# A change to a kernel

A Trainium2 kernel in raw Bass. Each change is traced through the code before it is run; then its result is given, and at the end why.

## The inputs

From the reference program:

~~~python
kernel_name = 'mk_gps_d1_gnn_r8_2c2545'
~~~

The reference program's inputs, by name, type and shape:

~~~text
x: float32 [6250, 256]
src: int32 [106250]
dst: int32 [106250]
L0_gnn_W0_0: float32 [256, 512]
L0_gnn_b0_0: float32 [512]
L0_gnn_W1_0: float32 [256, 512]
L0_gnn_b1_0: float32 [512]
L0_gnn_W0_1: float32 [512, 256]
L0_gnn_b0_1: float32 [256]
L0_gnn_W1_1: float32 [512, 256]
L0_gnn_b1_1: float32 [256]
L0_mix_Wq: float32 [256, 256]
L0_mix_bq: float32 [256]
L0_mix_Wk: float32 [256, 256]
L0_mix_bk: float32 [256]
L0_mix_Wv: float32 [256, 256]
L0_mix_bv: float32 [256]
L0_mix_Wfc: float32 [256, 256]
L0_mix_bfc: float32 [256]
L0_ffn_Wg: float32 [256, 8]
L0_ffn_bg: float32 [8]
L0_ffn_bias: float32 [8]
L0_ffn_W1: float32 [8, 256, 512]
L0_ffn_b1: float32 [8, 512]
L0_ffn_W2: float32 [8, 512, 256]
L0_ffn_b2: float32 [8, 256]
~~~

## The kernel

This version passes the check below. Parts that the changes do not touch are left out, as marked.

~~~python
import concourse.bass as bass
from concourse import mybir
from contextlib import ExitStack
F32, F16, I32 = mybir.dt.float32, mybir.dt.float16, mybir.dt.int32
U32, BF16 = mybir.dt.uint32, mybir.dt.bfloat16
ALU, ACT, AX = mybir.AluOpType, mybir.ActivationFunctionType, mybir.AxisListType
RADD = bass.bass_isa.ReduceOp.add
P = 128
N, D, F, EXPERTS, HEADS = 6250, 256, 512, 8, 8
EDGES = 106250
T = -(-N // P)
LAST = N - (T - 1) * P
# ... lines 13 to 16 left out
CAP = 20
WIN = P * CAP
U = T + 1
PACK = 7
# ... lines 21 to 30 left out
NBLK = (2 * N + EXPERTS * (BLK - 1)) // BLK
REG = -(-(N + BLK) // BLK) * BLK
# ... lines 33 to 37 left out
def gps_layer(nc, io):
    ctx = ExitStack()
    with ctx:
# ... lines 41 to 43 left out
        def sem(name):
            return ctx.enter_context(nc.semaphore(name))
# ... lines 46 to 51 left out
        xT_dram = nc.dram_tensor("xT_dram", [T * P, D], F32).ap()
# ... lines 53 to 57 left out
        class Words:
# ... lines 59 to 64 left out
            def f32(self, n):
                self.at += n
                assert self.at <= T * D, self.at
                return R3[:, self.at - n:self.at]
            def f16(self, n):
                n = -(-n // 2)
                self.at += n
                assert self.at <= T * D, self.at
                return R3h[:, 2 * (self.at - n):2 * self.at]
        wr = Words()
        NK, NG = PACK * CAP, T // PACK
        eD = wr.i32(E)
        wS, wD = wr.i32(T * CAP), wr.i32(T * CAP)
        uI, tI, sI, dI = (wr.i32(NK) for _ in range(4))
        uF, tF, badF, ownF, movF = (wr.f32(NK) for _ in range(5))
        key1 = wr.f16(T * CAP)
        key2, val2, low2k = (wr.f16(T * CAP * 2).rearrange("p (c k) -> p c k", k=2) for _ in range(3))
        within = wr.f32(T * CAP)
        at_pairs = wr.at
        same = wr.f16(PACK * CAP * CAP)
        ahead = wr.f16(PACK * CAP * CAP)
        wr.at = at_pairs
        below = wr.f16(T * NS)
        sampI = wr.i32(NS)
        sampF = wr.f16(NS)
        cntS = wr.f16(U)
        cntF = wr.f32(T)
        wr.at = at_pairs
        cover = wr.f16(T * TC)
# ... lines 94 to 96 left out
        iotaU = sb("iotaU", [P, U], F16)
# ... lines 98 to 124 left out
        stats = sb("stats", [P, 6])
        iota8 = sb("iota8", [P, 8])
        zeros32 = sb("zeros32", [P, D])
# ... lines 128 to 134 left out
        mv = sb("mv", [P, 2])
        rstd = sb("rstd", [P, 1])
# ... lines 137 to 152 left out
        banks = [ctx.enter_context(nc.psum_tensor(f"bank{i}", [P, 512], F32)) for i in range(8)]
        bank0h = banks[0][:, :].bitcast(F16)
        class Space:
            def __init__(self, at=0):
                self.at = at
            def f32(self, *shape):
                n = 1
                for s in shape:
                    n *= s
                ap = big[:, self.at:self.at + n]
                self.at += n
                assert self.at <= BIG, self.at
                return ap
            def f16(self, *shape):
                n = 1
                for s in shape:
                    n *= s
                ap = bigh[:, 2 * self.at:2 * self.at + n]
                self.at += -(-n // 2)
                assert self.at <= BIG, self.at
                return ap
            def i32(self, *shape):
                n = 1
                for s in shape:
                    n *= s
                ap = bigi[:, self.at:self.at + n]
                self.at += n
                assert self.at <= BIG, self.at
                return ap
# ... lines 182 to 188 stand in the diff
        base = [sp1.f16(U) for _ in range(2)]
        prod = sp1.f16(CAP * U)
        held = sp1.f32(CAP)
        rank2 = sp1.f16(CAP * 2).rearrange("p (c k) -> p c k", k=2)
        A12 = sp1.f16(2 * T * U).rearrange("p (k n) -> p k n", k=2)
        xs = sp1.f32(D + 1)
        xlo = sp1.f32(D)
# ... lines 196 to 203 stand in the diff
        sp2 = Space(at_T + 1024)
        WfT, Rs = (sp2.f32(2 * D).rearrange("p (k n) -> p k n", k=2) for _ in range(2))
        bqc = sp1.f32(2)
        rows = sp1.f32(9 * D).rearrange("p (r n) -> p r n", r=9)
        BK, BV, BFC, B01, B11, SV, SK, ZB, SPARE = range(9)
        sp3b = Space()
        OT = [sp3b.f16(P * QB).rearrange("p (m b) -> p m b", b=QB) for _ in range(Q)]
        OU = [sp3b.f16(P * QB).rearrange("p (m b) -> p m b", b=QB) for _ in range(Q)]
        Ab = [sp3b.f16(QB * P) for _ in range(Q)]
        aggr = sp3b.f32(2 * D)
        aggc = sp3b.f32(D)
        aggn = sp3b.f32(D)
        xres = sp3b.f32(D)
        x2n = sp3b.f32(D)
        x2s, x2m, x2r = sp3b.f32(6), sp3b.f32(2), sp3b.f32(1)
        first_row = sp3b.at
        xrow = [sp3b.f16(2 * D) for _ in range(2)]
        xtg = sp3b.f16(2 * D)
        pick = [sp3b.f32(2 * 8).rearrange("p (k n) -> p k n", k=2) for _ in range(2)]
        oneh = [sp3b.f16(8) for _ in range(2)]
        seen = sp3b.f16(8)
        at8 = sp3b.f32(8)
        at16 = sp3b.f32(2 * 8).rearrange("p (k n) -> p k n", k=2)
        slot2 = [sp3b.i32(2) for _ in range(2)]
# ... lines 228 to 231 left out
        gpart = sp3b.f16(2 * 24).bitcast(BF16).rearrange("p (k g n) -> p k g n", k=2, g=3)
        spo = Space(sp3b.at)
        oX = spo.f16(2 * D)
        oA = spo.f32(2 * D)
        oN = spo.f32(2 * D)
        oSel = spo.f16(P)
        oB = spo.f32(P)
        oM = spo.f32(P)
        oa, ob, ow = (spo.i32(1) for _ in range(3))
        obf, oc, od, oe = (spo.f32(1) for _ in range(4))
# ... lines 242 to 244 left out
        oHt, oHl = spd.f16(U), spd.f16(P)
        degT = spd.f32(P)
        spa = Space(spo.at)
        acc = [spa.f16(P * QB).rearrange("p (m b) -> p m b", b=QB) for _ in range(2)]
        sp4 = Space()
        hhi4, hlo4 = (sp4.f16(4 * W * P).rearrange("p (f n) -> p f n", f=4) for _ in range(2))
        h4 = [sp4.f32(4 * P) for _ in range(4)]
        WcP = [sp4.f16(4 * 2 * D).rearrange("p (f n) -> p f n", f=4) for _ in range(2)]
        xT4 = [sp4.f32(W * D) for _ in range(2)]
# ... lines 254 to 256 left out
        wout = sp4.f16(8 * F)
# ... lines 258 to 263 left out
        xb5 = [sp5.f16(2 * 2 * D).rearrange("p (j n) -> p j n", j=2) for _ in range(2)]
        xt5 = [sp5.f16(4 * BLK).rearrange("p (c n) -> p c n", c=4) for _ in range(2)]
        h32 = [sp5.f32(4 * BLK) for _ in range(2)]
        hhi, hlo = ([sp5.f16(4 * BLK) for _ in range(2)] for _ in range(2))
        y5 = [sp5.f32(2 * D) for _ in range(2)]
        gy = [sp5.f32(2 * D).rearrange("p (k n) -> p k n", k=2) for _ in range(RING)]
        o5 = [sp5.f32(D) for _ in range(4)]
# ... lines 271 to 275 left out
        cntf, nbf, endf, dltf = (sp6.f32(8) for _ in range(4))
# ... lines 277 to 280 left out
        expf, rowf, row2 = (sp6.f32(NBLK) for _ in range(3))
# ... lines 282 to 290 left out
        lraw = spt.f32(8)
        grows = spt.f32(3 * 8).rearrange("p (r n) -> p r n", r=3)
        lasting = spt.at
        tri = spt.f32(8 * 8).rearrange("p (a b) -> p a b", a=8)
        iotab = spt.f32(NBLK)
        base8 = spt.f32(8)
        lower, ones16 = spt.f16(P), spt.f16(P)
        assert spt.at <= BIG
        for s in (sp3b, spo, sp5, sp6):
            assert s.at <= TOP, (s.at, TOP)
        for s in (sp1, sp4):
            assert s.at <= lasting, (s.at, lasting)
        assert spo.at + EXPERTS * D <= TOP, (spo.at, TOP)
        bankh = [b[:, :].bitcast(F16) for b in banks]
        def w1(e, part, k, f):
            return RW[:, bass.ds(e * (8 * F) + (part * 2 * F + k * F + f * P), P)]
        def w2(e, part, f):
            return RW[:, bass.ds(e * (8 * F) + ((2 + part) * 2 * F + f * D), D)]
        s_const = sem("s_const")
# ... lines 310 to 316 stand in the diff
        s_win = sem("s_win")
        s_window = [sem(f"s_window{i}") for i in range(3)]
        s_oh = sem("s_oh")
        s_val = sem("s_val")
        s_before = sem("s_before")
        s_base = sem("s_base")
        s_rank = sem("s_rank")
        s_filed = sem("s_filed")
        s_table = sem("s_table")
        s_rev = sem("s_rev")
        s_mrg = sem("s_mrg")
        s_stat = sem("s_stat")
        s_std = sem("s_std")
        s_xn = sem("s_xn")
        s_xhi = sem("s_xhi")
        s_xl = sem("s_xl")
        s_xlo = sem("s_xlo")
        s_xt = sem("s_xt")
        s_xtc = sem("s_xtc")
# ... lines 336 to 348 left out
        s_oj = [sem(f"s_oj{i}") for i in range(2)]
        s_ox = [sem(f"s_ox{i}") for i in range(2)]
        s_oy = [sem(f"s_oy{i}") for i in range(2)]
        s_os = [sem(f"s_os{i}") for i in range(2)]
        s_ol = [sem(f"s_ol{i}") for i in range(2)]
        s_o1 = [sem(f"s_o1{i}") for i in range(2)]
        s_o2 = [sem(f"s_o2{i}") for i in range(2)]
        s_o3 = [sem(f"s_o3{i}") for i in range(2)]
        s_o4 = [sem(f"s_o4{i}") for i in range(2)]
        s_o5v = [sem(f"s_o5{i}") for i in range(2)]
        s_o6 = [sem(f"s_o6{i}") for i in range(2)]
        s_oo = [sem(f"s_oo{i}") for i in range(2)]
        s_bl = [sem(f"s_bl{i}") for i in range(2)]
        s_ab = [sem(f"s_ab{i}") for i in range(2)]
        s_ap = [sem(f"s_ap{i}") for i in range(2)]
        s_ag = [sem(f"s_ag{i}") for i in range(2)]
        s_an = [sem(f"s_an{i}") for i in range(2)]
        s_at = sem("s_at")
        s_ac = sem("s_ac")
# ... lines 368 to 374 stand in the diff
        s_sc2 = sem("s_sc2")
        s_ch = sem("s_ch")
        s_cl = sem("s_cl")
        s_hp = sem("s_hp")
        s_hr = sem("s_hr")
        s_hl = sem("s_hl")
        s_yp = sem("s_yp")
        s_yh = sem("s_yh")
        s_zc = sem("s_zc")
        s_yl = sem("s_yl")
        s_wl = sem("s_wl")
        s_wq = sem("s_wq")
        s_wr = sem("s_wr")
        s_wt = sem("s_wt")
        s_wc = sem("s_wc")
        s_wh = sem("s_wh")
        s_wo = sem("s_wo")
        s_wst = sem("s_wst")
# ... lines 393 to 418 left out
        s_tx = sem("s_tx")
        s_xc = sem("s_xc")
        s_up = sem("s_up")
        s_ua = sem("s_ua")
        s_us = sem("s_us")
        s_dp = sem("s_dp")
        s_da = sem("s_da")
        s_yst = [sem(f"s_yst{i}") for i in range(2)]
        s_gy = [sem(f"s_gy{i}") for i in range(RING)]
        s_oc = sem("s_oc")
        s_o5 = [sem(f"s_o5_{i}") for i in range(4)]
        block = ctx.enter_context(nc.Block())
        @block.sync
        def _(sp):
            sp.wait_ge(s_blank, 1)
            zrows = zeros32[:, :].bitcast(F16).rearrange("p (a c) -> p a c", a=1).to_broadcast([P, 2, 2 * D])
            v = io["dst"][0:(P - 1) * E].rearrange("(p c) -> p c", c=E)
            sp.dma_start(eD[0:112, 0:E], v[0:112, :]).then_inc(s_edges, 16)
# ... lines 437 to 445 stand in the diff
                r = sp.value_load(winI[0:1, t:t + 1], min_val=0, max_val=EDGES - WIN)
                for end, arr in (("src", wS), ("dst", wD)):
# ... lines 448 to 454 stand in the diff
                sp.dma_start(dst, io[name].rearrange("(k p) n -> p k n", p=P)).then_inc(s_w, 16)
            for name, r in (("L0_mix_bk", BK), ("L0_mix_bv", BV), ("L0_mix_bfc", BFC),
                            ("L0_gnn_b0_1", B01), ("L0_gnn_b1_1", B11)):
                sp.dma_start(rows[0:1, r, :], io[name].rearrange("(a n) -> a n", a=1)).then_inc(s_w, 16)
# ... lines 459 to 476 stand in the diff
                rows4 = xT_dram[g * (W * P):(g + 1) * (W * P), :] if isinstance(g, int) else \
                    xT_dram[bass.ds(g * (W * P), W * P), :]
# ... lines 479 to 485 stand in the diff
                for par in range(2):
                    sp.wait_ge(s_yp, k * (2 * W) + par * W)
                    load4(2 * k + par, par)
            sp.wait_ge(s_yp, T - W)
            load4(T // W - 1, 0)
            sp.wait_ge(s_yp, W + T)
            sp.wait_ge(s_wst, 16 * EXPERTS)
            sp.wait_ge(s_yl, 1 + T)
            sp.wait_ge(s_zc, 3 + T)
            sp.dma_start(graw, io["L0_ffn_Wg"].rearrange("(k p) n -> p k n", p=P)).then_inc(s_gl, 16)
            for r, name in enumerate(("L0_ffn_bg", "L0_ffn_bias")):
                sp.dma_start(grows[0:1, r, :], io[name].rearrange("(a n) -> a n", a=1)).then_inc(s_wg, 16)
            sp.dma_start(xres, io["x"][0:P, :]).then_inc(s_xr, 16)
            sp.dma_start(b2b.rearrange("p e n -> p (e n)"),
                         io["L0_ffn_b2"].rearrange("(a e) n -> a (e n)", a=1).to_broadcast([P, EXPERTS * D]))\
              .then_inc(s_b2, 16)
            with sp.Fori(1, T - 1) as t:
                sp.wait_ge(s_xrf, t + 1)
                sp.dma_start(xres, io["x"][bass.ds(t * P, P), :]).then_inc(s_xr, 16)
            sp.wait_ge(s_xrf, T)
            sp.dma_start(xres[0:LAST, :], io["x"][(T - 1) * P:N, :]).then_inc(s_xr, 16)
# ... lines 507 to 528 left out
            with sp.Fori(2, NBLK // 2) as k:
# ... lines 530 to 534 left out
            for t in range(T):
                nrow = P if t < T - 1 else LAST
                sp.wait_ge(s_oc, t + 1)
                sp.dma_start(io["out"][t * P:t * P + nrow, :], o5[t % 4][0:nrow, :]).then_inc(s_o5[t % 4], 16)
# ... lines 539 to 541 left out
        def _(pool):
# ... lines 543 to 545 left out
            nc.gpsimd.iota(iotaU[:, :], [[1, U]], base=0, channel_multiplier=0, **allow)
# ... lines 547 to 563 left out
            nc.gpsimd.memset(zeros32[:, :], 0.0)
# ... lines 565 to 596 left out
            def overflow(L):
                if L == 0:
                    for i, end in enumerate(("src", "dst")):
                        pool.dma_start(ends_dram[i, 0:P - 1, :],
                                       io[end][0:(P - 1) * E].rearrange("(p c) -> p c", c=E)).then_inc(s_ends, 16)
                        pool.dma_start(ends_dram[i, P - 1:P, 0:LASTE],
                                       io[end][(P - 1) * E:EDGES].rearrange("(a n) -> a n", a=1)).then_inc(s_ends, 16)
# ... lines 604 to 608 left out
                pool.dma_start(feat_dram[T * P:(T + 1) * P, :], zeros32[:, :].bitcast(F16)).then_inc(s_of[L], 16)
                for i in range(2):
                    pool.dma_start(sum_dram[:, i * D:(i + 1) * D].rearrange("(t p) c -> p t c", p=P),
                                   zeros32[:, :].rearrange("p (a c) -> p a c", a=1).to_broadcast([P, T + 2, D]))\
                        .then_inc(s_of[L], 16)
                wait(s_of[L], 64)
                with pool.Fori(0, E) as c:
                    for i in range(2):
                        m = 2 * c + i
                        pool.dma_start(oa, ends_dram[i, :, bass.ds(c, 1)]).then_inc(s_oi[L], 16)
                        pool.dma_start(ob, ends_dram[1 - i, :, bass.ds(c, 1)]).then_inc(s_oj[L], 16)
                        wait(s_oi[L], m * 16 + 16)
                        wait(s_oj[L], m * 16 + 16)
                        pool.indirect_dma_start(out=oX, out_offset=None, in_=feat_dram,
                                                in_offset=bass.IndirectOffsetOnAxis(ap=oa, axis=0)).then_inc(s_ox[L], 16)
                        pool.indirect_dma_start(out=oA, out_offset=None, in_=sum_dram,
                                                in_offset=bass.IndirectOffsetOnAxis(ap=ob, axis=0)).then_inc(s_oy[L], 16)
                        wait(s_o5v[L], m + 1)
                        pool.indirect_dma_start(out=sum_dram, out_offset=bass.IndirectOffsetOnAxis(ap=ow, axis=0),
                                                in_=oN, in_offset=None).then_inc(s_os[L], 16)
                        wait(s_os[L], m * 16 + 16)
                with pool.Fori(0, T) as t:
                    pool.dma_start(oA, sum_dram[bass.ds(t * P, P), :]).then_inc(s_ol[L], 16)
                    wait(s_o6[L], t + 1)
            lacking = pool.value_load(flag[0:1, 0:1])
            pool.wait_ge(s_xlo, 1 + T)
# ... lines 635 to 641 stand in the diff
                if first:
                    w1s, w2s, b1s = (io[f"L0_ffn_{n}"][0:1] for n in ("W1", "W2", "b1"))
                else:
                    w1s, w2s, b1s = (io[f"L0_ffn_{n}"][bass.ds(e, 1)] for n in ("W1", "W2", "b1"))
                pool.dma_start(wraw[:, 0:2 * F].rearrange("p (k n) -> p k n", k=2),
                               w1s.rearrange("a (k p) n -> p (a k) n", p=P)).then_inc(s_wl, 16)
                pool.dma_start(wraw[:, 2 * F:4 * F].rearrange("p (k n) -> p k n", k=4),
                               w2s.rearrange("a (k p) n -> p (a k) n", p=P)).then_inc(s_wl, 16)
                pool.dma_start(braw, b1s.rearrange("a (f p) -> p (a f)", p=P)).then_inc(s_wl, 16)
                wait(s_wq, e + 1)
                nc.gpsimd.partition_all_reduce(nr3, sq3, P, RADD).then_inc(s_wr, 1)
                wait(s_wh, e + 1)
                wait(s_wo, e + 1)
                dst = w_dram[0, :, :] if first else w_dram[bass.ds(e, 1), :, :].rearrange("a p c -> (a p) c")
                pool.dma_start(dst, wout).then_inc(s_wst, 16)
            expert(0, True)
            with pool.Fori(1, EXPERTS) as e:
                expert(e, False)
# ... lines 660 to 670 left out
            def scatter(t, par, rows=P):
                wait(s_slot2, t + 1)
                for k in range(2):
                    pool.indirect_dma_start(
                        out=rows_dram, out_offset=bass.IndirectOffsetOnAxis(ap=slot2[par][0:rows, k:k + 1], axis=0),
                        in_=xrow[par][0:rows, :], in_offset=None).then_inc(s_sx[par], 16)
            with pool.Fori(0, T // 2) as k:
                scatter(2 * k, 0)
                scatter(2 * k + 1, 1)
            scatter(T - 1, 0, LAST)
# ... lines 681 to 685 left out
            for t in range(T):
                nrow = P if t < T - 1 else LAST
# ... lines 688 to 695 left out
        def _(dve):
            v = nc.vector
            v.memset(eD[:, LASTE:E], OVROW).then_inc(s_blank, 1)
            v.memset(small[:, 2:3], 0.0).then_inc(s_xtc, 1)
# ... lines 700 to 711 left out
            def wide(ap, shape):
                return ap.rearrange("p (a n) -> p a n", a=1).to_broadcast(shape)
            def deep(ap, shape):
                return ap.rearrange("p (n a) -> p n a", a=1).to_broadcast(shape)
            def twice(ap, n, m):
                return ap.rearrange("p n (a k) -> p n a k", a=1).to_broadcast([P, n, m, 2])
            def inturn(ap, n, m):
                return ap.rearrange("p (a m k) -> p a m k", a=1, k=2).to_broadcast([P, n, m, 2])
# ... lines 720 to 727 left out
            v.tensor_tensor(bv, deep(tiles[:, :], [P, T, NS]), wide(sampF, [P, T, NS]), ALU.is_gt)
# ... lines 729 to 735 left out
            v.tensor_scalar(winI[:, :], winF[:, :], 0.0, float(EDGES - WIN), ALU.max, ALU.min).then_inc(s_win, 1)
            def prepare(g):
                sl = slice(g * NK, (g + 1) * NK)
                dve.wait_ge(s_window[g % 3], (g // 3 + 1) * 2 * PACK * 16)
# ... lines 740 to 743 left out
                dve.drain()
                v.tensor_copy(uF, uI)
                v.tensor_copy(tF, tI)
                v.tensor_scalar(val2[:, sl, :], deep(sI, [P, NK, 2]), 1.0, None, ALU.add)
                v.tensor_scalar(low2k[:, sl, :], deep(dI, [P, NK, 2]), 1.0, None, ALU.add)
                dve.drain()
                def tile(ap):
                    return ap.rearrange("p (t c) -> p t c", c=CAP)
                mine = deep(tiles[:, g * PACK:(g + 1) * PACK], [P, PACK, CAP])
                v.tensor_tensor(tile(badF), tile(tF), mine, ALU.not_equal)
                v.tensor_tensor(tile(ownF), tile(uF), mine, ALU.is_equal)
                dve.drain()
                v.scalar_tensor_tensor(out=tile(movF), in0=tile(ownF), scalar=half[:, 0:1],
                                       in1=deep(back[:, g * PACK:(g + 1) * PACK], [P, PACK, CAP]),
                                       op0=ALU.mult, op1=ALU.mult)
                v.scalar_tensor_tensor(out=tF, in0=badF, scalar=64.0, in1=uF, op0=ALU.mult, op1=ALU.add)
                dve.drain()
                v.tensor_tensor(key1[:, sl], tF, movF, ALU.add)
# ... lines 762 to 770 stand in the diff
                                wide(earlier[:, :], [P, PACK, CAP * CAP]), ALU.mult)
                dve.drain()
                v.tensor_reduce(within[:, sl], ahead.rearrange("p (c n) -> p c n", n=CAP), AX.X, ALU.add)
                dve.drain()
            def onehots(t, par):
# ... lines 776 to 786 stand in the diff
                sl = slice(t * CAP, (t + 1) * CAP)
                dve.wait_ge(s_base, t + 1)
                v.tensor_tensor(prod.rearrange("p (c u) -> p c u", u=U), OH[par].rearrange("p (c u) -> p c u", u=U),
                                wide(base[par], [P, CAP, U]), ALU.mult)
                dve.drain()
                v.tensor_reduce(held, prod.rearrange("p (c u) -> p c u", u=U), AX.X, ALU.add)
# ... lines 793 to 804 stand in the diff
                dve.wait_ge(s_std, t + 1)
# ... lines 806 to 812 stand in the diff
                dve.wait_ge(s_xlo, t + 1)
                v.scalar_tensor_tensor(out=xlo, in0=xs[:, 0:D], scalar=S, in1=R2[:, bass.ds(t * 2 * D, D)],
                                       op0=ALU.mult, op1=ALU.subtract).then_inc(s_xl, 1)
            v.memset(xs[:, D:D + 1], 1.0)
            prepare(0)
            onehots(0, 0)
            for t in range(T):
                variance(t)
                if t + 1 < T:
                    onehots(t + 1, (t + 1) % 2)
                normal(t)
                ranks(t, t % 2)
                low(t)
                if t % PACK == PACK // 2 and t // PACK + 1 < NG:
                    prepare(t // PACK + 1)
            tv, uv = (x[:, 0:T * TC].rearrange("p (t u) -> p t u", u=TC) for x in (TT, TU))
            dst, src = (A12[:, i, :].rearrange("p (t u) -> p t u", u=U) for i in range(2))
            for i, (tab, own) in enumerate(((tv, dst), (uv, src))):
                for b in range(T // RB + 1):
                    n = min(RB, T - b * RB)
                    dve.wait_ge(s_rev, i * (T // RB + 1) + b + 1)
                    v.tensor_tensor(tab[:, :, b * RB:b * RB + n], own[:, :, b * RB:b * RB + n],
                                    banks[b][:, 0:n * U].rearrange("p (u t) -> p t u", t=U)[:, 0:T, :], ALU.add)\
                     .then_inc(s_mrg, 1)
            dve.drain()
            hd, ld = (A12[:, i, 0:(T - 1) * U + T:U + 1] for i in range(2))
# ... lines 839 to 854 left out
            v.tensor_scalar(fit[:, :], banks[4][:, 0:1], float(2 * EDGES), None, ALU.is_equal)
# ... lines 856 to 873 left out
            v.tensor_copy(rows[0:1, SV, :], banks[4][0:1, 0:D])
            copied(v.scalar_tensor_tensor(out=rows[0:1, SK, :], in0=rows[0:1, BK, :], scalar=float(N),
                                          in1=banks[4][0:1, D:2 * D], op0=ALU.mult, op1=ALU.add))
            dve.wait_ge(s_pm, 6)
            copied(v.scalar_tensor_tensor(out=PTs, in0=k2(banks[0][:, :]), scalar=1.0 / N, in1=hmask,
# ... lines 879 to 883 left out
            v.tensor_tensor(rows[0:1, ZB, :], banks[3][0:1, 0:D], rows[0:1, BFC, :], ALU.add)
            v.tensor_tensor(bhs[:, :], bh[:, 0, :], bh[:, 1, :], ALU.add)
            dve.drain()
            v.tensor_tensor(rows[0:1, SPARE, :], rows[0:1, ZB, :], rows[0:1, B01, :], ALU.add)
            dve.drain()
            copied(v.tensor_tensor(rows[0:1, ZB, :], rows[0:1, SPARE, :], rows[0:1, B11, :], ALU.add))
# ... lines 890 to 916 left out
            def pairs(L, n, q, col):
                dve.wait_ge(s_bl[L], n + 1)
                for out, tab in ((OT, TT), (OU, TU)):
                    kb = tab[:, bass.ds(col, QB)].rearrange("p (a b) -> p a b", a=1).to_broadcast([P, P, QB])
                    last = v.tensor_tensor(out[q], iotaB[:, :, :], kb, ALU.is_equal)
# ... lines 922 to 946 left out
            def finish2(t):
# ... lines 948 to 959 left out
                v.bn_stats(x2s, x2)
# ... lines 961 to 972 left out
            def logits2(t, par, rows=P):
# ... lines 974 to 985 left out
                if rows < P:
                    v.memset(oneh[par], 0.0)
                dve.drain()
                v.tensor_tensor(pick[par], wide(iota8[:, :], [P, 2, 8]), deep(mif[:, bass.ds(t * 2, 2)], [P, 2, 8]), ALU.is_equal)
                dve.drain()
                v.tensor_tensor(oneh[par][0:rows, :], pick[par][0:rows, 0, :], pick[par][0:rows, 1, :], ALU.add)\
                 .then_inc(s_oneh, 1)
            def slots2(t, par):
# ... lines 994 to 997 left out
                v.tensor_tensor(at16, pick[par], wide(at8, [P, 2, 8]), ALU.mult)
# ... lines 999 to 1003 left out
            def tables():
# ... lines 1005 to 1012 left out
                v.tensor_tensor(tri8, tri, wide(nbf, [P, 8, 8]), ALU.mult)
# ... lines 1014 to 1018 left out
                v.tensor_tensor(past, deep(iotab, [P, NBLK, 8]), wide(endf, [P, NBLK, 8]), ALU.is_ge)
# ... lines 1020 to 1022 left out
                v.tensor_tensor(jump, past, wide(dltf, [P, NBLK, 8]), ALU.mult)
# ... lines 1024 to 1033 left out
            def overflow(L, rd):
                with dve.Fori(0, E) as c:
                    for i in range(2):
# ... lines 1037 to 1039 left out
                        if L == 0:
# ... lines 1041 to 1046 left out
                            v.tensor_scalar(oHt, iotaU[:, :], otF, None, ALU.is_equal)
                            v.tensor_scalar(oHl, iotaR[:, :], olF, None, ALU.is_equal).then_inc(s_oh49, 1)
# ... lines 1049 to 1051 left out
                        v.tensor_scalar(oSel, banks[0][:, 0:P], obf, None, ALU.is_equal).then_inc(s_o3[L], 1)
# ... lines 1053 to 1074 left out
                    dve.drain()
                    v.tensor_scalar(rd1[:, :], rd1[:, :], 1.0 / S, None, ALU.mult)
                    dve.drain()
                with dve.Fori(0, T) as t:
                    dve.wait_ge(s_ol[L], t * 16 + 16)
                    v.scalar_tensor_tensor(out=oN[:, 0:D], in0=oA[:, D:2 * D], scalar=1.0 / S, in1=oA[:, 0:D],
                                           op0=ALU.mult, op1=ALU.add)
                    dve.drain()
                    v.scalar_tensor_tensor(out=oN[:, D:2 * D], in0=oN[:, 0:D], scalar=rd[:, bass.ds(t, 1)],
                                           in1=R3[:, bass.ds(t * D, D)], op0=ALU.mult, op1=ALU.add)
                    dve.drain()
                    v.tensor_copy(R3[:, bass.ds(t * D, D)], oN[:, D:2 * D]).then_inc(s_o6[L], 1)
                dve.drain()
            dve.drain()
            lacking = dve.value_load(flag[0:1, 0:1])
            with dve.If(lacking > 0):
                dve.wait_ge(s_r3, 1)
                overflow(0, rd1)
            def tile1(t, par):
                for q in range(Q):
                    pairs(0, t * Q + q, q, t * TC + q * QB)
                    degree(q, par)
            tile1(0, 0)
            tile1(1, 1)
            dve.wait_ge(s_r3, 1)
            finish1(0)
            with dve.Fori(0, T // 2) as k:
                for par in range(2):
                    t = 2 * k + par + 1
                    tile1(t + 1, par)
                    place1(t - 1)
                    finish1(t)
            place1(T - 1)
            def tile4(n, i):
                dve.wait_ge(s_yh, n + 1)
                bank = banks[Y4(i)]
                v.scalar_tensor_tensor(out=R3[:, bass.ds(n * D, D)], in0=bank[:, D:2 * D], scalar=unsc,
                                       in1=zb[:, :], op0=ALU.mult, op1=ALU.add)
                dve.wait_ge(s_yl, n + 1)
                v.scalar_tensor_tensor(out=ylo, in0=bank[:, 0:D], scalar=ysc, in1=R2[:, bass.ds(n * 2 * D, D)],
                                       op0=ALU.mult, op1=ALU.subtract).then_inc(s_zc, 1)
            def low4(g):
                for h, (t0, tn) in enumerate(HALF):
                    for f in range(4):
# ... lines 1119 to 1156 left out
            with dve.Fori(0, T // W) as g:
# ... lines 1158 to 1201 left out
            with dve.Fori(1, T // 2) as k:
# ... lines 1203 to 1207 left out
            logits2(T - 1, 0, LAST)
# ... lines 1209 to 1221 left out
            v.tensor_tensor(match, deep(mif, [P, 2 * T, 8]), wide(iota8[:, :], [P, 2 * T, 8]), ALU.is_equal)
            dve.drain()
            v.tensor_tensor(match, match, wide(shift8, [P, 2 * T, 8]), ALU.mult)
# ... lines 1225 to 1228 left out
            def split5(b, par):
                dve.wait_ge(s_dp, b + 1)
                for h in range(2):
                    dve.wait_ge(s_ua, b * 2 + (4 + h + 1))
                    sl = slice(h * 2 * BLK, (h + 1) * 2 * BLK)
# ... lines 1234 to 1248 left out
            with dve.Fori(0, NBLK // 2 - 1) as k:
# ... lines 1250 to 1255 left out
            for t in range(T):
                nrow = P if t < T - 1 else LAST
# ... lines 1258 to 1264 left out
                v.scalar_tensor_tensor(out=o[0:nrow, :], in0=y[0:nrow, 1, :], scalar=gw[0:nrow, t, 2:3],
                                       in1=o[0:nrow, :], op0=ALU.mult, op1=ALU.add).then_inc(s_oc, 1)
        @block.scalar
        def _(act):
            a = nc.scalar
            act.wait_ge(s_const, 1)
            for n, c in ((1, s_xlo), (4, s_ab[0]), (4, s_ab[1]), (2, s_ag[0]), (2, s_ag[1]),
                         (4, s_hr), (1, s_yl), (4, s_ua), (2, s_xc)):
                a.activation(cred[:, 0:1], ones[:, 0:1], ACT.Copy).then_inc(c, n)
                act.drain()
            def base1(t):
                act.wait_ge(s_before, t + 1)
                if t >= 2:
                    act.wait_ge(s_rank, t - 1)
                a.activation(base[t % 2], banks[t % 2][:, 0:U], ACT.Copy).then_inc(s_base, 1)
            def table1(t):
                act.wait_ge(s_filed, t + 1)
                a.activation(A12[:, :, t * U:(t + 1) * U],
                             banks[2 + t % 2][:, 0:2 * U].rearrange("p (k u) -> p k u", k=2), ACT.Copy)\
# ... lines 1284 to 1291 stand in the diff
            def parts1(t):
                act.wait_ge(s_xn, t + 1)
                a.activation(R2[:, bass.ds(t * 2 * D, D)], xs[:, 0:D], ACT.Copy, scale=S).then_inc(s_xhi, 1)
                place1(t)
                act.wait_ge(s_xl, t + 1)
                a.activation(R2[:, bass.ds(t * 2 * D + D, D)], xlo, ACT.Copy, scale=S).then_inc(s_xlo, 1)
            base1(0)
            for t in range(T):
                deviation1(t)
                if t + 1 < T:
                    base1(t + 1)
                if t:
                    table1(t - 1)
                parts1(t)
            table1(T - 1)
            act.wait_ge(s_w, 16 * 16)
            act.wait_ge(s_vm, 8)
            for j, src in enumerate((W0s, W1s, bhs[:, :], Wc[:, :, 0:D], Wc[:, :, D:2 * D])):
                dst = sqs[:, 0:4] if j == 2 else sqs.rearrange("p (k n) -> p k n", k=2 if j < 2 else 4)
                last = a.activation(dst, src, ACT.Square, accum_out=small[:, 35 + j:36 + j])
                act.drain()
            a.activation(cred[:, 1:2], ones[:, 0:1], ACT.Copy).then_inc(s_sq, 1)
            act.wait_ge(s_sp, 1)
            a.activation(small[:, 40:45], banks[3][:, 0:5], ACT.Sqrt).then_inc(s_sr, 1)
            def evac(L, n, q):
# ... lines 1317 to 1319 left out
                a.activation(Ab[q][:, 0:n], banks[BB(q)][:, 0:n], ACT.Copy).then_inc(s_ab[L], 1)
            def copy(L, t, bank):
                act.wait_ge(s_ap[L], (t + 1) * Q + Q)
                act.wait_ge(s_an[L], t + 1)
                a.activation(aggr, bank[:, :], ACT.Copy).then_inc(s_ag[L], 1)
# ... lines 1325 to 1327 left out
            def high2(t, par, half):
# ... lines 1329 to 1331 left out
                a.activation(xrow[par][:, 0:D], x2n, ACT.Copy, scale=S).then_inc(s_h2, 1)
            def turned2(t):
                act.wait_ge(s_t2, t + 1)
                a.activation(xtg, bankh[6][:, 0:2 * D], ACT.Copy).then_inc(s_g2, 1)
# ... lines 1336 to 1345 left out
            def aggregate(L):
# ... lines 1347 to 1349 left out
                if L == 0:
                    with act.Fori(0, T // 2) as k:
                        iterate(0, 2 * k + 1, None, banks[7])
                        iterate(0, 2 * k + 2, None, banks[5])
                else:
                    iterate(1, 1, (0, 0, None), banks[7])
                    iterate(1, 2, (1, 1, None), banks[5])
                    with act.Fori(1, T // 2) as k:
# ... lines 1358 to 1363 left out
            def squares(e):
# ... lines 1365 to 1371 left out
                a.activation(cred[:, 1:2], ones[:, 0:1], ACT.Copy).then_inc(s_wq, 1)
# ... lines 1373 to 1376 left out
            def highs(e):
                act.wait_ge(s_wc, e + 1)
                sf = sc6.bitcast(F32)
                for j in range(2):
                    last = a.activation(wout[:, 2 * j * 2 * F:(2 * j + 1) * 2 * F], wraw[:, j * 2 * F:(j + 1) * 2 * F],
                                        ACT.Copy, scale=sf[:, j:j + 1])
# ... lines 1383 to 1385 left out
            a.activation(WcP[0], Wc[:, :, :], ACT.Copy, scale=csc).then_inc(s_ch, 1)
# ... lines 1387 to 1389 left out
            with act.Fori(0, T // W) as g:
# ... lines 1391 to 1401 left out
                for i in range(W):
                    n = g * W + i
                    act.wait_ge(s_yp, n + 1 + W)
                    a.activation(R2[:, bass.ds(n * 2 * D, D)],
                                 banks[Y4(i)][:, 0:D], ACT.Copy, scale=ysc).then_inc(s_yh, 1)
                    act.wait_ge(s_zc, n + 4)
                    a.activation(R2[:, bass.ds(n * 2 * D + D, D)], ylo, ACT.Copy, scale=S).then_inc(s_yl, 1)
# ... lines 1409 to 1418 left out
            def turn5(b, par):
                act.wait_ge(s_tx, b + 3)
                act.wait_ge(s_up, b * 2 + 2)
                a.activation(xt5[par].rearrange("p c n -> p (c n)"), bankh[4 + par][:, :], ACT.Copy).then_inc(s_xc, 1)
# ... lines 1423 to 1437 left out
            with act.Fori(0, NBLK // 2 - 1) as k:
# ... lines 1439 to 1443 left out
        def _(pe):
            mm = nc.tensor.matmul
            pe.wait_ge(s_const, 1)
            for n, c in ((1, s_xt), (Q, s_bl[0]), (Q, s_bl[1]), (Q, s_ap[0]), (Q, s_ap[1]),
                         (W, s_yp), (2, s_dp), (2, s_tx), (4, s_up)):
                mm(banks[6][:, 0:P], zeros16[:, :], zeros16[:, :], start=True, stop=True).then_inc(c, n)
            for h in range(2):
                mm(banks[6 + h][:, :], zeros16[:, :], zeros16[:, 0:1].to_broadcast([P, 512]), start=True, stop=False)
            def before1(t, par):
                pe.wait_ge(s_oh, t + 1)
                if t >= 2:
                    pe.wait_ge(s_base, t - 1)
                for c in range(CAP):
                    last = mm(banks[par][:, 0:U], lower, OH[par][:, c * U:(c + 1) * U], start=(c == 0), stop=(c == CAP - 1))
                last.then_inc(s_before, 1)
            def file1(t, par):
                pe.wait_ge(s_val, t + 1)
                pe.wait_ge(s_rank, t + 1)
                if t >= 2:
# ... lines 1463 to 1469 stand in the diff
                pe.wait_ge(s_xtc, t + 1)
                for h in range(2):
                    nc.tensor.transpose(banks[5][:, h * P:(h + 1) * P], xs[:, h * P:(h + 1) * P], ident[:, :])
                for h in range(2):
                    last = mm(banks[6 + h][:, 0:D + 1], xs[:, h * P:(h + 1) * P], xs[:, 0:D + 1],
                              start=False, stop=False)
                last.then_inc(s_xt, 1)
            pe.wait_ge(s_cnt, 1)
            mm(banks[4][:, 0:T], ones16, cntS[:, 0:T], start=True, stop=True).then_inc(s_fp, 1)
            before1(0, 0)
            for t in range(T):
                if t + 1 < T:
                    before1(t + 1, (t + 1) % 2)
                gram(t)
                file1(t, t % 2)
            pe.wait_ge(s_table, T)
            pe.wait_ge(s_base, T)
            for i in range(2):
                for b in range(T // RB + 1):
# ... lines 1489 to 1491 left out
                    mm(banks[b][:, 0:n * U], flip[:, :], A12[:, 1 - i, b * RB * U:(b * RB + n) * U],
# ... lines 1493 to 1498 left out
            for i, wgt in enumerate((Wk, Wv, Wfc)):
                if i == 0:
                    pe.wait_ge(s_xtc, T + 1)
# ... lines 1502 to 1517 left out
            for vt in range(2):
# ... lines 1519 to 1521 left out
                mm(o, rows[0:1, SV, vt * P:(vt + 1) * P], rows[0:1, BK, :], start=False, stop=False)
                last = mm(o, rows[0:1, BV, vt * P:(vt + 1) * P], rows[0:1, SK, :], start=False, stop=True)
# ... lines 1524 to 1539 left out
            mm(banks[4][:, 0:D], ones[0:1, :], rows[0:1, ZB, :], start=True, stop=True).then_inc(s_pm, 1)
# ... lines 1541 to 1546 left out
            def overflow(L):
                if L == 0:
                    mm(banks[2][0:T, 0:P], zeros16[:, 0:T], zeros16[:, :], start=True, stop=False)
                with pe.Fori(0, E) as c:
# ... lines 1551 to 1627 left out
            def tiles3(L):
                tile3(L, 0, None, None, banks[5])
                if L == 0:
                    degrees(0, 0)
                    with pe.Fori(0, T // 2) as k:
# ... lines 1633 to 1636 left out
                else:
                    tile3(1, 1, (0, 0), None, banks[7])
                    tile3(1, 2, (1, 1), (0, 0), banks[5])
                    with pe.Fori(1, T // 2) as k:
# ... lines 1641 to 1683 left out
            with pe.Fori(0, T // W // 2) as k2:
# ... lines 1685 to 1746 left out
            with pe.Fori(0, NBLK // 2 - 1) as k:
# ... lines 1748 to 1754 left out
_INS = ["x", "src", "dst", "L0_gnn_W0_0", "L0_gnn_b0_0", "L0_gnn_W1_0", "L0_gnn_b1_0", "L0_gnn_W0_1",
        "L0_gnn_b0_1", "L0_gnn_W1_1", "L0_gnn_b1_1", "L0_mix_Wq", "L0_mix_bq", "L0_mix_Wk", "L0_mix_bk",
        "L0_mix_Wv", "L0_mix_bv", "L0_mix_Wfc", "L0_mix_bfc", "L0_ffn_Wg", "L0_ffn_bg", "L0_ffn_bias",
        "L0_ffn_W1", "L0_ffn_b1", "L0_ffn_W2", "L0_ffn_b2"]
def kernel(**inputs):
# ... lines 1760 to 1764 left out
    arrays, io = {}, {}
    for name in _INS:
        a = _np.ascontiguousarray(inputs[name])
        arrays[f"in_{name}_dram"] = a
        io[name] = nc.dram_tensor(f"in_{name}_dram", a.shape, _mybir.dt.from_np(a.dtype), kind="ExternalInput").ap()
    io["out"] = nc.dram_tensor("out_dram", (N, D), _mybir.dt.float32, kind="ExternalOutput").ap()
    gps_layer(nc, io)
    r = _run(nc, [arrays], core_ids=[0])
    return r.results[0]["out_dram"]
~~~

## The check

Each version is built for the chip and then run in the instruction-level simulator with its race detector on. The run must end, and the outputs must be finite and agree with the reference within bounds. A version can fail by a data race, a semaphore race, a deadlock, NaN or inf, wrong values, a read of memory that it has not written, or a refusal by the build. The simulator fills memory that was never written with NaN and refuses most reads of bytes that still belong to an earlier tile. The race detector takes semaphore waits and drains, with what follows from them, as order. Queue order serves between TensorE's matmuls and transposes, except in the row-tile case below; on another engine it does not order a compute instruction's write after an earlier compute instruction's read, whatever the distance. It also counts as data races, when nothing orders them, two engines on one PSUM bank and 32-partition quadrant, reads included; two matmuls from different row tiles of one tiling mode into one bank and quadrant; and two Pool instructions in which different Q7 cores both read or both write the same 16 partitions, the cores being counted from each operand's start partition. A wait on an engine's compute instruction covers its earlier compute instructions. Most reads of SBUF or PSUM bytes last written under another tensor's name are refused, padding included.

## Change 1, to the kernel above

~~~diff
--- before.py
+++ after.py
@@ -182,7 +182,7 @@
         sp1 = Space()
         OH = [sp1.f16(CAP * U) for _ in range(2)]
         at_L = sp1.at
-        V = [sp1.f16(CAP * 2 * U) for _ in range(2)]
+        V = [sp1.f16(CAP * 2 * U) for _ in range(3)]
         R1 = [sp1.f16(CAP * P) for _ in range(2)]
         at_T = at_L + 4 * 2 * D
         sqs = big[:, at_T:at_T + 1024]
@@ -196,8 +196,8 @@
         Gs = sp1.f32(2 * (D + 1)).rearrange("p (k n) -> p k n", k=2)
         Wq, Wk, Wv, Wfc = (sp1.f32(2 * D).rearrange("p (k n) -> p k n", k=2) for _ in range(4))
         hmask = sp1.f32(2 * D).rearrange("p (k n) -> p k n", k=2)
-        xin = sp1.f32(D)
-        xst = sp1.f32(D)
+        xin = [sp1.f32(D) for _ in range(2)]
+        xst = [sp1.f32(D) for _ in range(2)]
         sp2 = Space(at_L)
         WkT, WvT, B1s, PTs = (sp2.f32(2 * D).rearrange("p (k n) -> p k n", k=2) for _ in range(4))
         assert sp2.at <= at_T
@@ -310,7 +310,7 @@
         s_iota = sem("s_iota")
         s_blank = sem("s_blank")
         s_edges = sem("s_edges")
-        s_x = sem("s_x")
+        s_x = [sem("s_x0"), sem("s_x1")]
         s_xz = sem("s_xz")
         s_w = sem("s_w")
         s_cnt = sem("s_cnt")
@@ -368,7 +368,7 @@
         s_xr = sem("s_xr")
         s_xrf = sem("s_xrf")
         s_x4 = [sem(f"s_x4{i}") for i in range(2)]
-        s_xT = sem("s_xT")
+        s_xT = [sem("s_xT0"), sem("s_xT1")]
         s_sq = sem("s_sq")
         s_sp = sem("s_sp")
         s_sr = sem("s_sr")
@@ -437,9 +437,9 @@
             sp.dma_start(eD[112:127, 0:E], v[112:127, :]).then_inc(s_edges, 16)
             sp.dma_start(eD[127:128, 0:LASTE],
                          io["dst"][(P - 1) * E:EDGES].rearrange("(a n) -> a n", a=1)).then_inc(s_edges, 16)
-            sp.dma_start(xin, io["x"][0:P, :]).then_inc(s_x, 16)
-            sp.wait_ge(s_win, 1)
-            for t in range(T):
+            sp.dma_start(xin[0], io["x"][0:P, :]).then_inc(s_x[0], 16)
+            sp.dma_start(xin[1], io["x"][P:2 * P, :]).then_inc(s_x[1], 16)
+            def stretch(t):
                 g = t // PACK
                 if t % PACK == 0 and g >= 3:
                     sp.wait_ge(s_window[g % 3], (g // 3) * 2 * PACK * 16)
@@ -448,7 +448,9 @@
                     sp.dma_start(arr[:, t * CAP:(t + 1) * CAP],
                                  io[end][bass.ds(r, WIN)].rearrange("(p c) -> p c", c=CAP))\
                       .then_inc(s_window[g % 3], 16)
-            sp.dma_start(rows[0:1, SPARE, 0:64], io["L0_mix_bk"][0:64].rearrange("(a n) -> a n", a=1)).then_inc(s_xT, 16)
+            sp.wait_ge(s_win, 1)
+            for t in range(PACK):
+                stretch(t)
             for name, dst in (("L0_mix_Wq", Wq), ("L0_mix_Wk", Wk), ("L0_mix_Wv", Wv), ("L0_mix_Wfc", Wfc),
                               ("L0_gnn_W0_0", W0s), ("L0_gnn_W1_0", W1s),
                               ("L0_gnn_W1_1", Wc[:, :, 0:D]), ("L0_gnn_W0_1", Wc[:, :, D:2 * D])):
@@ -459,18 +461,22 @@
             sp.dma_start(bqc, io["L0_mix_bq"].rearrange("(k p) -> p k", p=P)).then_inc(s_w, 16)
             sp.dma_start(bh[:, 0, :], io["L0_gnn_b0_0"].rearrange("(k p) -> p k", p=P)).then_inc(s_w, 16)
             sp.dma_start(bh[:, 1, :], io["L0_gnn_b1_0"].rearrange("(k p) -> p k", p=P)).then_inc(s_w, 16)
-            with sp.Fori(1, T - 1) as t:
-                sp.wait_ge(s_xn, t)
-                sp.dma_start(xin, io["x"][bass.ds(t * P, P), :]).then_inc(s_x, 16)
-                sp.wait_ge(s_xtc, t + 1)
-                sp.dma_start(xT_dram[bass.ds(t * P - P, P), :], xst).then_inc(s_xT, 16)
-            sp.wait_ge(s_xn, T - 1)
-            sp.dma_start(xin[LAST:P, :], zeros32[LAST:P, :]).then_inc(s_xz, 16)
-            sp.wait_ge(s_xz, 16)
-            sp.dma_start(xin[0:LAST, :], io["x"][(T - 1) * P:N, :]).then_inc(s_x, 16)
-            for t in (T - 2, T - 1):
-                sp.wait_ge(s_xtc, t + 2)
-                sp.dma_start(xT_dram[t * P:(t + 1) * P, :], xst).then_inc(s_xT, 16)
+            for t in range(T):
+                if t + PACK < T:
+                    stretch(t + PACK)
+                if t + 2 < T:
+                    sp.wait_ge(s_xn, t + 1)
+                    if t + 2 < T - 1:
+                        sp.dma_start(xin[t % 2], io["x"][(t + 2) * P:(t + 3) * P, :]).then_inc(s_x[t % 2], 16)
+                    else:
+                        sp.dma_start(xin[t % 2][LAST:P, :], zeros32[LAST:P, :]).then_inc(s_xz, 16)
+                        sp.wait_ge(s_xz, 16)
+                        sp.dma_start(xin[t % 2][0:LAST, :], io["x"][(T - 1) * P:N, :]).then_inc(s_x[t % 2], 16)
+                if t:
+                    sp.wait_ge(s_xtc, t + 1)
+                    sp.dma_start(xT_dram[(t - 1) * P:t * P, :], xst[(t - 1) % 2]).then_inc(s_xT[(t - 1) % 2], 16)
+            sp.wait_ge(s_xtc, T + 1)
+            sp.dma_start(xT_dram[(T - 1) * P:T * P, :], xst[(T - 1) % 2]).then_inc(s_xT[(T - 1) % 2], 16)
             sp.wait_ge(s_const, 1)
             sp.dma_start(rows_dram[SPARE_ROW:ROWS, :].rearrange("(p j) c -> p j c", j=2), zrows).then_inc(s_pad, 16)
             def load4(g, par):
@@ -479,7 +485,8 @@
                 sp.dma_start(xT4[par].rearrange("p (t c) -> p t c", t=W),
                              rows4.rearrange("(t p) c -> p t c", p=P)).then_inc(s_x4[par], 16)
             sp.wait_ge(s_ac, 1 + T)
-            sp.wait_ge(s_xT, 16 + 16 * T)
+            sp.wait_ge(s_xT[0], 16 * ((T + 1) // 2))
+            sp.wait_ge(s_xT[1], 16 * (T // 2))
             load4(0, 0)
             load4(1, 1)
             with sp.Fori(1, T // W // 2) as k:
@@ -635,7 +642,8 @@
             with pool.If(lacking > 0):
                 overflow(0)
             pool.wait_ge(s_ac, 1 + T)
-            pool.wait_ge(s_xT, 16 + 16 * T)
+            pool.wait_ge(s_xT[0], 16 * ((T + 1) // 2))
+            pool.wait_ge(s_xT[1], 16 * (T // 2))
             def expert(e, first):
                 if not first:
                     wait(s_wst, e * 16)
@@ -762,9 +770,9 @@
                 v.tensor_tensor(key2[:, sl, :], deep(tF, [P, NK, 2]), deep(movF, [P, NK, 2]), ALU.add)
                 dve.drain()
                 for i in range(PACK):
-                    ks = key1[:, g * NK + i * CAP:g * NK + (i + 1) * CAP]
-                    v.tensor_tensor(same[:, i * CAP * CAP:(i + 1) * CAP * CAP].rearrange("p (a b) -> p a b", b=CAP),
-                                    wide(ks, [P, CAP, CAP]), deep(ks, [P, CAP, CAP]), ALU.is_equal)
+                    ks = slice(g * NK + i * CAP, g * NK + (i + 1) * CAP)
+                    v.tensor_tensor(same[:, i * CAP * CAP:(i + 1) * CAP * CAP].rearrange("p (a m k) -> p a m k", a=CAP, k=2),
+                                    inturn(key1[:, ks], CAP, CAP // 2), twice(key2[:, ks, :], CAP, CAP // 2), ALU.is_equal)
                 dve.drain()
                 v.tensor_tensor(ahead.rearrange("p (i n) -> p i n", i=PACK),
                                 same.rearrange("p (i n) -> p i n", i=PACK),
@@ -776,11 +784,13 @@
                 sl = slice(t * CAP, (t + 1) * CAP)
                 oh = OH[par].rearrange("p (c m k) -> p c m k", c=CAP, k=2)
                 if t >= 2:
-                    dve.wait_ge(s_filed, t - 1)
+                    dve.wait_ge(s_before, t - 1)
                 v.tensor_tensor(oh, inturn(iotaU[:, :], CAP, U // 2), twice(key2[:, sl, :], CAP, U // 2),
                                 ALU.is_equal).then_inc(s_oh, 1)
                 dve.drain()
-                vv = V[par].rearrange("p (c j m k) -> p c j m k", c=CAP, j=2, k=2)
+                if t >= 3:
+                    dve.wait_ge(s_filed, t - 2)
+                vv = V[t % 3].rearrange("p (c j m k) -> p c j m k", c=CAP, j=2, k=2)
                 v.tensor_tensor(vv[:, :, 0, :, :], oh, twice(low2k[:, sl, :], CAP, U // 2), ALU.mult)
                 v.tensor_tensor(vv[:, :, 1, :, :], oh, twice(val2[:, sl, :], CAP, U // 2), ALU.mult).then_inc(s_val, 1)
             def ranks(t, par):
@@ -793,12 +803,14 @@
                 dve.drain()
                 v.tensor_tensor(rank2, deep(held, [P, CAP, 2]), deep(within[:, sl], [P, CAP, 2]), ALU.add)
                 dve.drain()
+                if t >= 2:
+                    dve.wait_ge(s_filed, t - 1)
                 v.tensor_tensor(R1[par].rearrange("p (c m k) -> p c m k", c=CAP, k=2),
                                 inturn(iotaR[:, :], CAP, P // 2), twice(rank2, CAP, P // 2),
                                 ALU.is_equal).then_inc(s_rank, 1)
             def variance(t):
-                dve.wait_ge(s_x, 16 * t + 16)
-                v.bn_stats(stats[:, :], xin)
+                dve.wait_ge(s_x[t % 2], 16 * (t // 2) + 16)
+                v.bn_stats(stats[:, :], xin[t % 2])
                 dve.drain()
                 v.bn_aggr(mv[:, :], stats[:, :]).then_inc(s_stat, 1)
             def normal(t):
@@ -806,7 +818,7 @@
                 v.reciprocal(rstd[:, :], rstd[:, :])
                 dve.drain()
                 dve.wait_ge(s_xt, t + 1)
-                v.tensor_scalar(xs[:, 0:D], xin, mv[:, 0:1], rstd[:, 0:1],
+                v.tensor_scalar(xs[:, 0:D], xin[t % 2], mv[:, 0:1], rstd[:, 0:1],
                                 ALU.subtract, ALU.mult).then_inc(s_xn, 1)
             def low(t):
                 dve.wait_ge(s_xhi, t + 1)
@@ -1284,8 +1296,9 @@
                  .then_inc(s_table, 1)
             def place1(t):
                 act.wait_ge(s_xt, t + 2)
-                act.wait_ge(s_xT, 16 * t + 16)
-                a.activation(xst, banks[5][:, 0:D], ACT.Copy).then_inc(s_xtc, 1)
+                if t >= 2:
+                    act.wait_ge(s_xT[t % 2], 16 * (t // 2))
+                a.activation(xst[t % 2], banks[5][:, 0:D], ACT.Copy).then_inc(s_xtc, 1)
             def deviation1(t):
                 act.wait_ge(s_stat, t + 1)
                 a.activation(rstd[:, :], mv[:, 1:2], ACT.Sqrt, bias=epsc[:, :]).then_inc(s_std, 1)
@@ -1463,7 +1476,7 @@
                     pe.wait_ge(s_table, t - 1)
                 for c in range(CAP):
                     last = mm(banks[2 + par][:, 0:2 * U], R1[par][:, c * P:(c + 1) * P],
-                              V[par][:, c * 2 * U:(c + 1) * 2 * U], start=(c == 0), stop=(c == CAP - 1))
+                              V[t % 3][:, c * 2 * U:(c + 1) * 2 * U], start=(c == 0), stop=(c == CAP - 1))
                 last.then_inc(s_filed, 1)
             def gram(t):
                 pe.wait_ge(s_xn, t + 1)
~~~

### Trace

**Step 1. Hunks in order.**
- `V` goes from two to three buffers in `sp1`. `R1` and all later `sp1` names shift.
- `xin` and `xst` become pairs.
- `s_x` and `s_xT` become pairs.
- SP prologue: two x loads. The window loads move into `stretch(t)`, and only `for t in range(PACK)` runs up front. The dummy `s_xT` load is gone.
- SP main loop: `Fori(1, T - 1)` becomes an unrolled `for t in range(T)` with `stretch(t + PACK)`, an x load for t+2 and the store of tile t-1.
- The final `s_xT` waits on SP and Pool are split by parity.
- `prepare`: `same` is compared through `key1` and `key2` as 4-D views.
- `onehots`: waits on `s_before`, then `s_filed`, and writes `V[t % 3]`.
- `ranks`: new `s_filed` wait before `R1`.
- `variance`, `normal`, `place1`, `file1`: new indices and counts.

**Step 2. Constants.** T = 49, LAST = 106, U = 50, CAP = 20, PACK = 7, NK = 140, NG = 7. V is 2000 f16 = 1000 words per buffer. `sp1` grows by 1000 + 256 + 256 = 1512 words. Its limit `lasting` rests on left-out lines, so the total cannot be compared with it.

**Step 3. Overlay of `sp2` on V and R1.** `sp2` ends at at_L + 4096 words. V and R1 now span 3000 + 2560 = 5560 words, so `sp2` still lies within them. `table1(T-1)` waits `s_filed` T before ACT writes `sqs`, which closes that overlay for ACT.

**Step 4. x loads.** Does the load of tile t+2 wait for the last reader of `xin[t % 2]`? That reader is `normal(t)`, which raises `s_xn` to t+1, and SP waits `s_xn` t+1. `variance(t)` waits `16 * (t // 2) + 16`: t=0 needs 16, t=24 needs 208, t=48 needs 400. Even tiles 0 to 48 make 25 loads, 400. Within one parity the next load follows `s_xn`, which follows the earlier full count, so increments do not mix. For tile 48 (loop t=46), the pad rows 106 to 127 are written and `s_xz` awaited before the row load. These counts hold.

**Step 5. xst.** `place1(t)` waits `s_xT[t % 2]` at 16 * (t // 2). t=2 needs one even store (tile 0); t=48 needs 24 even stores (tiles 0 to 46). SP stores tile t-1 after `s_xtc` t+1; the counter starts at 1 and `place1(t-1)` makes it t+1. Final totals are 25 even and 24 odd stores, matching `(T + 1) // 2` and `T // 2`.

**Step 6. V, OH and R1 reuse.** OH[par] at t is read by PE in `before1(t-2)`, covered by `s_before` t-1; its DVE readers, the V multiply and `prod`, are followed by drains in `ranks`. V[t % 3] was read by `file1(t-3)`, which raises `s_filed` to t-2: the quoted wait. R1[par] was read by `file1(t-2)`, s_filed t-1: the quoted wait before its write. PE reads `V[t % 3]` after `s_val` t+1. All match.

**Step 7. The new `same` operands.** `inturn(key1[:, ks], 20, 10)` has shape [P, 20, 10, 2]; `twice(key2[:, ks, :], 20, 10)` has the same shape. Both keys come from tF + movF. The equality is symmetric, so result (a, b) is unchanged. `key2` is drained before use.

**Step 8. Window loads against `prepare`.** Could `prepare(g)` wait for windows that SP has not issued yet? DVE calls `prepare(t // PACK + 1)` when `t % PACK == PACK // 2`, so `prepare(1)` runs at DVE t=3, after `normal(3)` and `low(3)`. It waits `s_window[1]` at (0 + 1) * 2 * 7 * 16 = 224. This needs both arrays of tiles 7 to 13, 14 DMAs.

SP issues tiles 0 to 6 up front, all for `s_window[0]`. The rest comes one tile per loop trip:
- t=0: `stretch(7)`, then wait `s_xn` 1.
- t=1: `stretch(8)`, wait `s_xn` 2, wait `s_xtc` 2, store 0.
- t=2: `stretch(9)`, wait `s_xn` 3, wait `s_xtc` 3, store 1.
- t=3: `stretch(10)`, wait `s_xn` 4 (met by `normal(3)`), wait `s_xtc` 4 (`place1(2)`), store 2.
- t=4: `stretch(11)`, then wait `s_xn` 5.

`s_window[1]` has then received tiles 7, 8, 9, 10 and 11: 10 DMAs, 160. Tiles 12 and 13 are issued on trips t=5 and t=6, behind the `s_xn` 5 wait.

**Step 9. Can `s_xn` reach 5?** It is raised only by `normal(t)`. `normal(4)` stands in DVE trip t=4, behind `prepare(1)` in DVE's in-order stream. `onehots(4, 0)` and `normal(3)` come before `prepare(1)`, but `normal(4)` does not. So DVE holds at 160 < 224 and SP holds at `s_xn` 4 < 5.

**Step 10. Is there another source for `s_window[1]`?** Group 4 also uses index 1, but its tiles 28 to 34 come on later trips of the same SP loop. The printed increments on it are only in `stretch`. In the earlier code all 49 tiles were issued before the x loop, with no `s_xn` wait between them, so that order did not depend on DVE progress. The initial seven tiles give a lead of 7 tiles over SP's trip number, while `prepare(1)` at t=3 needs tile 13, a lead of 10. The cycle closes on every schedule.

**Step 11. A second place.** `xst` now lies farther out in `big`, and `s_xT` is awaited only by `place1`, SP and Pool. A phase 3 buffer such as `acc` could overlap it, but Q, QB and several space lines are left out. It is met only after phase 1, hence later than step 9.

**Step 12. Weighing.** The x, xst, V, OH and R1 counts agree. The interleaving of `stretch(t + PACK)` with the `s_xn` wait is the fault: SP needs `normal(4)` before it issues tiles 12 and 13, and DVE needs those tiles before `normal(4)`. No data value is involved. The space assert remains an unformable risk at build. The forecast is a hang at the first `prepare` inside the loop.

Verdict before the run: it deadlocks (chance of passing: 2 in 100).

### Result

The version deadlocked.

~~~text
DeadlockException: Deadlock detected!
simulate(): machine quiescent with 11 timeline(s) still parked — deadlock:
  Core 0: SP waits for DVE, DVE waits for SP.
  The program has branches, so an instruction said to be still to come may never run.
  Core 0: SP is stuck at I-246 (DMACopy, kernel.py:470): s_xn (Sem124) is 4 and must be >= 5. DVE I-2276 (TensorScalarPtr, kernel.py:821) would add 1, but comes 40 instructions after I-2231, where DVE is stuck; 44 more instructions would add to it.
  Core 0: DVE is stuck at I-2231 (TensorScalarPtr, kernel.py:748): s_window1 (Sem111) is 160 and must be >= 224. SP I-260 (DMACopy, kernel.py:448) would add 16, but comes 6 instructions after I-246, where SP is stuck; 17 more instructions would add to it.
  Core 0: ACT is stuck at I-6155 (Activation, kernel.py:1304): s_stat (Sem122) is 4 and must be >= 5. DVE I-2265 (BNStatsAggregate, kernel.py:815) would add 1, but comes 33 instructions after I-2231, where DVE is stuck; 44 more instructions would add to it.
  Core 0: PE is stuck at I-8190 (EventSemaphore, j
~~~

## Trying a fix

Steps 8 and 9 found it: SP's s_xn 4 against 5 and DVE's s_window1 160 against 224 are their cycle. `prepare` on trip t needs tile t + 10; a lead of `2 * PACK` in both the prologue and the loop supplies it, keeping whole groups and the interleaving.

~~~diff
--- before.py
+++ after.py
@@ -450,5 +450,5 @@
                       .then_inc(s_window[g % 3], 16)
             sp.wait_ge(s_win, 1)
-            for t in range(PACK):
+            for t in range(2 * PACK):
                 stretch(t)
             for name, dst in (("L0_mix_Wq", Wq), ("L0_mix_Wk", Wk), ("L0_mix_Wv", Wv), ("L0_mix_Wfc", Wfc),
@@ -463,6 +463,6 @@
             sp.dma_start(bh[:, 1, :], io["L0_gnn_b1_0"].rearrange("(k p) -> p k", p=P)).then_inc(s_w, 16)
             for t in range(T):
-                if t + PACK < T:
-                    stretch(t + PACK)
+                if t + 2 * PACK < T:
+                    stretch(t + 2 * PACK)
                 if t + 2 < T:
                     sp.wait_ge(s_xn, t + 1)
~~~

Tiles 7 to 13 now precede the first s_xn wait. Later, tile t + 10 is issued on SP trip t - 4, and the last group by trip 34 while `prepare(6)` runs on trip 38. The s_window totals are unchanged, and each reuse still waits for its earlier group. The remaining risk is the shifted `sp1` layout: later buffers may meet `xst` or `rows` where no wait covers the last reader, which left-out lines decide. Chance of passing: 84 in 100.

The patched version failed with a data race.

~~~text
RaceCondition: Single-core race (core 0)
WRITE(big) without proper synchronization with prior op READ(big) that updates s_xT1 to 384, but this WRITE only waited on s_xT1 >= 368. The prior op is SDMA packets on HWDGE queue of SP (qSPDynamicHW) engines 0,1,2,3,4,5,6,7,8,9,10,11,12,13,14,15 (#214 on engine 0).
Prior Instruction I-907 :  SP DMACopy wait:S[s_xtc]>=49 out=[dt.float32@xT_dram_set+1540096:[[256, 128], [1, 256]]] in=[dt.float32@big_set+13955:[[17330, 128], [1, 256]]] queue=qSPDynamicHW mode=Copy oob_is_err=True cce_op=AluOpType.bypass single_packet=False ant_dge_precooked=True  update:S[s_xT1]+=16
Current Instruction I-3853 : DVE TensorTensor out=[dt.float16@big_set+28100:[[34660, 128], [1, 512]]] in=[dt.float16@big_set:[[34660, 128], [1, 512]], dt.float16@big_set+512:[[34660, 128], [1, 512]]] op=AluOpType.add 
~~~

### A second try, on top of the first

The first fault is gone, and a data race it hid now shows. SP I-907, the store of tile 47, reads `xst[1]` from word 13955 and makes s_xT1 384. DVE I-3853 writes from f16 offset 28100, word 14050, knowing only 368, the count of `place1(47)`. `spo` adds 1607 words, so that target is likely `acc[0]`. The change's third `V` buffer and the doubled `xin` and `xst` moved the stage there; step 11 suspected such an overlay. DVE must have both final totals before phase 3. Its waits go ahead of `lacking`, so `overflow` is covered too. Pool's `overflow` loads `oa` and its neighbours in the same words while its own s_xT waits come later, so the same two waits go before its branch. The end of the message is cut.

~~~diff
--- before.py
+++ after.py
@@ -639,4 +639,6 @@
                     wait(s_o6[L], t + 1)
             lacking = pool.value_load(flag[0:1, 0:1])
+            pool.wait_ge(s_xT[0], 16 * ((T + 1) // 2))
+            pool.wait_ge(s_xT[1], 16 * (T // 2))
             pool.wait_ge(s_xlo, 1 + T)
             with pool.If(lacking > 0):
@@ -1099,4 +1101,6 @@
                 dve.drain()
             dve.drain()
+            dve.wait_ge(s_xT[0], 16 * ((T + 1) // 2))
+            dve.wait_ge(s_xT[1], 16 * (T // 2))
             lacking = dve.value_load(flag[0:1, 0:1])
             with dve.If(lacking > 0):
~~~

The totals 400 and 384 cover all 25 even and 24 odd stores, the one behind I-907 included. No cycle arises: these stores need only `place1` and SP's earlier waits, and phase 1 is behind DVE at that line. The remaining risk is another moved buffer, `bqc` or `rows`, now under a phase 3 tensor with a reader that left-out lines do not order. Their PE readers likely finish before DVE's last `s_pm` wait, which keeps that risk moderate. Chance of passing: 80 in 100.

The patched version passed the check.

The run confirms both cures on the simulator; the patched version was not run on a chip. The patch cures the faults and gives up the overlap of DVE's `overflow` and phase 3 start with the last `xst` stores. That `oa` shares their words is a guess at left-out lines, as is `acc[0]`. The second try says that DVE must have both totals, but the message names only s_xT1, and `xst[0]` ends at word 13955, below the reported write at 14050. The wait on `s_xT[0]` is a precaution for other buffers, which no run shows to be needed. Pool's new waits were not tested alone, no message shows whether a run enters `overflow`, and Pool's later s_xT waits are now redundant.

## Why change 1 failed

Each engine's stream stops at an unmet wait, so two engines hang when each missing increment stands behind the other's wait; this comes from the code and the first message. Before the change, all 49 window tiles were issued ahead of any `s_xn` wait. The Trainium skill's page "Debugging Trainium Hangs" names unsatisfiable semaphore waits as a cause of hangs, so a chip would hang too (not run).

The second fault has its own rule. A DMA that reads a buffer must be known finished to a compute engine before that engine's later write there, as by a wait for the full count of the DMA's semaphore, directly or through other waits. The same holds for a later DMA write, except where it follows the read within one ring, that is one queue of one DMA engine. `place1(t)` waits only for the stores before its own on the same parity, so the last store of each parity is left uncovered. Before the change the single stage lay 1512 words lower than `xst[1]` does now, and DVE's phase 3 writes passed the check without such a wait.

The trace in hindsight. The trace's forecast of a hang was right, and steps 8 and 9 decided it. Step 2 left the check of the `sp1` total against its limit open because `lasting` rests on unprinted lines; the build succeeded, which settles that doubt.

Step 11 rested on left-out lines, yet it pointed at the fault that came next. The first run stopped in phase 1 and could not test it. With the deadlock cured, the second run reported the race on the stage of the stores. The forecast of the first try named that risk as well, but its patch added no wait for it. The patched version gives DVE and Pool the totals of 400 and 384, and it passed.

To carry over. When up-front loads are interleaved into a loop that waits on the consumer's progress, compare, at each group wait of the consumer, the last load it needs with the loads that the producer can issue before a wait that the consumer meets only after that group wait. When added buffers move later ones in a shared space, check that each later write to the new words is ordered after the last DMA that reads them, directly or through other waits.
